# A change to a kernel

A Trainium2 kernel in Tile for eight cores. Each change is traced through the code before it is run; then its result is given, and at the end why.

## The inputs

From the reference program:

~~~python
kernel_name = 'mk_adaln_d1_jaxref_r8_c11021'
~~~

The reference program's inputs, by name, type and shape, before any split over the cores:

~~~text
L0_attn_hidden_states: bfloat16 [16, 256, 128]
L0_attn_Wq: bfloat16 [128, 128]
L0_attn_Wk: bfloat16 [128, 128]
L0_attn_Wv: bfloat16 [128, 128]
L0_attn_Wg: bfloat16 [128, 128]
L0_attn_Wo: bfloat16 [128, 128]
L0_attn_sk_w1: bfloat16 [128, 16]
L0_attn_sk_w2: bfloat16 [16, 256]
L0_attn_sk_b2: bfloat16 [256]
L0_attn_sv_w1: bfloat16 [128, 16]
L0_attn_sv_w2: bfloat16 [16, 256]
L0_attn_sv_b2: bfloat16 [256]
L0_attn_gnorm_w: bfloat16 [32]
L0_ffn_router_ln_w: bfloat16 [128]
L0_ffn_router_ln_b: bfloat16 [128]
L0_ffn_router_w: bfloat16 [128, 8]
L0_ffn_router_b: bfloat16 [8]
L0_ffn_exp_ln_w: bfloat16 [8, 128]
L0_ffn_exp_ln_b: bfloat16 [8, 128]
L0_ffn_w1: bfloat16 [8, 128, 512]
L0_ffn_b1: bfloat16 [8, 512]
L0_ffn_w2: bfloat16 [8, 512, 128]
L0_ffn_b2: bfloat16 [8, 128]
L0_ffn_out_ln_w: bfloat16 [128]
L0_ffn_out_ln_b: bfloat16 [128]
L0_c: bfloat16 [16, 128]
L0_wmod: bfloat16 [128, 768]
~~~

## The kernel

This version passes the check below. Parts that the changes do not touch are left out, as marked.

~~~python
import numpy as np
import ml_dtypes
import concourse.bass as bass
from concourse import mybir
BF = mybir.dt.bfloat16
F32 = mybir.dt.float32
ALU = mybir.AluOpType
AF = mybir.ActivationFunctionType
AX = mybir.AxisListType
ALL = ("core_a", "core_b", "hbm")
GROUPS = [list(range(8))]
EPS = 1e-5
# ... lines 13 to 32 left out
def kernel(tc, ins, outs):
    nc = tc.nc
    with nc.allow_low_precision(reason="bf16 matmul operands"):
        _body(tc, nc, {k.replace("L0_", ""): v[(slice(None),) * len(v.shape)] for k, v in ins.items()}, outs[0][:, :, :])
def _body(tc, nc, I, out):
    V, S, G, T, SP = nc.vector, nc.scalar, nc.gpsimd, nc.tensor, nc.sync
    consts = nc.inline_tensor(_tables(), name="tabs")
    from contextlib import ExitStack
    with ExitStack() as es:
        W = es.enter_context(tc.tile_pool(name="w", bufs=1))
        P = es.enter_context(tc.tile_pool(name="p", bufs=2))
# ... lines 44 to 46 left out
        def ps_h(name, dt=F32, n=512):
            return PS.tile([128, n], dt, name=name, tag="h", bufs=2)
        def ps_m(name, dt=F32, n=512):
            return PS.tile([128, n], dt, name=name, tag="a1", bufs=3)
        def ps_b(b, name, dt=F32, n=512):
            return PS.tile([128, n], dt, name=name, tag="a%d" % b, bufs=3)
        S.preload_act_table_set("natural_log_exp_and_others")
# ... lines 54 to 59 left out
        trig, tri, ident, ones = tab[:, 0:512], tab[:, 512:640], tab[:, 640:768], tab[:, 768:896]
        wmod = W.tile([128, 768], BF, name="wmod")
        lw1 = W.tile([128, 32], BF, name="lw1")
        lw2 = W.tile([32, 512], BF, name="lw2")
        b2bc = W.tile([128, 512], BF, name="b2bc")
        wts = {n: W.tile([128, 128], BF, name=n) for n in ("Wq", "Wk", "Wo")}
        vgw = W.tile([128, 256], BF, name="vgw")
        w1raw = W.tile([128, 512], BF, name="w1raw")
        b1row = W.tile([1, 512], BF, name="b1row")
        wr = W.tile([128, 8], BF, name="wr")
        brow = W.tile([1, 8], BF, name="brow")
        b2e = W.tile([8, 128], BF, name="b2e")
# ... lines 72 to 74 left out
        x2 = W.tile([128, 4, 128], BF, name="x2")
        warm = W.tile([128, 512], BF, name="warm")
        V.memset(warm[:].bitcast(F32), 0.0)
        V.memset(lw2[:], 0.0)
        SP.dma_start(x[:], xsrc.rearrange("b (j p) d -> p (b j) d", p=128))
        S.dma_start(Rc[:], I["c"])
        S.dma_start(tab[:, 512:896], consts[:, 512:896])
        SP.dma_start(wmod[:], I["wmod"])
        SP.dma_start(wts["Wk"][:], I["attn_Wk"])
        S.dma_start(wts["Wq"][:], I["attn_Wq"])
        SP.dma_start(lw1[:, 0:16], I["attn_sk_w1"])
        SP.dma_start(lw1[:, 16:32], I["attn_sv_w1"])
        S.dma_start(tab[:, 0:512], consts[:, 0:512])
        SP.dma_start(lw2[0:16, 0:256], I["attn_sk_w2"])
        SP.dma_start(lw2[16:32, 256:512], I["attn_sv_w2"])
        SP.dma_start(b2bc[:, 0:256], I["attn_sk_b2"].unsqueeze(0).broadcast_to([128, 256]))
        SP.dma_start(b2bc[:, 256:512], I["attn_sv_b2"].unsqueeze(0).broadcast_to([128, 256]))
        SP.dma_start(vgw[:, 0:128], I["attn_Wv"])
        SP.dma_start(vgw[:, 128:256], I["attn_Wg"])
        G.dma_start(Re[0:1, :], I["ffn_exp_ln_w"])
        G.dma_start(Re[1:2, :], I["ffn_exp_ln_b"])
        G.dma_start(w1raw[:], I["ffn_w1"][0])
        G.dma_start(b1row[:], I["ffn_b1"])
        G.dma_start(R[0:1, :].rearrange("a (r i) -> a r i", r=4), I["attn_gnorm_w"].unsqueeze(0).unsqueeze(0).broadcast_to([1, 4, 32]))
        G.dma_start(R[1:2, :], I["ffn_router_ln_w"].unsqueeze(0))
        G.dma_start(R[2:3, :], I["ffn_router_ln_b"].unsqueeze(0))
        SP.dma_start(wr[:], I["ffn_router_w"])
        SP.dma_start(brow[:], I["ffn_router_b"].unsqueeze(0))
        SP.dma_start(wts["Wo"][:], I["attn_Wo"])
        SP.dma_start(x2[:].rearrange("p (b j) d -> p b (j d)", b=2), xsrc.rearrange("b (p j) d -> p b (j d)", p=128))
        SP.dma_start(olnw[:], I["ffn_out_ln_w"].unsqueeze(0).broadcast_to([128, 128]))
        SP.dma_start(olnb[:], I["ffn_out_ln_b"].unsqueeze(0).broadcast_to([128, 128]))
        SP.dma_start(b2e[:], I["ffn_b2"])
        w2src = I["ffn_w2"].rearrange("e (p c) h -> p e (c h)", c=4)
        w2v = w2[:].rearrange("p e c h -> p e (c h)")
        SP.dma_start(w2v[:, 0:4, :], w2src[:, 0:4, :])
        SP.dma_start(w2v[:, 4:8, :], w2src[:, 4:8, :])
        epsc = W.tile([128, 1], F32, name="epsc")
        V.memset(epsc[:], EPS)
        onec = W.tile([128, 1], F32, name="onec")
        V.memset(onec[:], 1.0)
        mhalf = W.tile([128, 8], F32, name="mhalf")
        V.memset(mhalf[:], -0.5)
        o128 = W.tile([128, 128], BF, name="o128")
        V.memset(o128[:], 1.0 / 128)
        kz = W.tile([128, 2, 4, 256], BF, name="kz")
        V.memset(kz[:].bitcast(F32), 0.0)
        wvz = W.tile([128, 4, 512], BF, name="wvz")
        V.memset(wvz[:].bitcast(F32), 0.0)
        def warmup(n):
# ... lines 125 to 136 stand in the diff
            return S.activation(dst, l[:], AF.Exp, scale=-0.5)
        def rsqrt_pool(dst, var, nm, n):
            l = P.tile([128, n], F32, name="ve_" + nm)
            V.tensor_scalar(l[:], var, EPS, None, ALU.add)
            G.tensor_tensor(dst, l[:], mhalf[:, 0:n], ALU.pow)
        warmup(8)
        st1 = W.tile([128, 4, 6], F32, name="st1")
        mv1 = W.tile([128, 4, 2], F32, name="mv1")
        for j in range(4):
            V.bn_stats(st1[:, j, :], x[:, j, :])
        for j in range(4):
            V.bn_aggr(mv1[:, j, :], st1[:, j, :])
        colp = ps_h("colp")
        T.matmul(colp[:, 0:2], Rc[:], ident[0:2, 0:2], start=True, stop=True)
# ... lines 151 to 153 left out
        rsqrt_act(rs1[:], mv1[:, :, 1], "rs1", 4)
        ec = W.tile([128, 2], F32, name="ec")
        S.activation(ec[:], ccol[:], AF.Exp, scale=-1.0)
        V.tensor_scalar(ec[:], ec[:], 1.0, None, ALU.add)
        rc = W.tile([128, 2], F32, name="rc")
        V.reciprocal(rc[:], ec[:])
        sc = W.tile([128, 2], BF, name="sc")
        V.tensor_tensor(sc[:], ccol[:], rc[:], ALU.mult)
        xh = W.tile([128, 4, 128], BF, name="xh")
        for j in range(4):
            V.tensor_scalar(xh[:, j, :], x[:, j, :], mv1[:, j, 0:1], rs1[:, j : j + 1], ALU.subtract, ALU.mult)
        modp = ps_h("modp")
        for m in range(2):
            T.matmul(modp[:, 2 * m : 2 * m + 2], wmod[:, 128 * m : 128 * m + 128], sc[:], start=True, stop=True)
# ... lines 168 to 170 left out
        V.tensor_scalar(ca[:], modp[:, 2:4], 1.0, None, ALU.add)
        hT = W.tile([128, 512], BF, name="hT")
        for b in range(2):
            xT = ps_b(b, "xT", BF)
            for j in range(2):
                T.transpose(xT[:, 128 * j : 128 * j + 128], xh[:, 2 * b + j, :], ident)
            hs = hT[:, 256 * b : 256 * b + 256]
            if b == 0:
                S.activation(hs, xT[:, 0:256], AF.Identity, bias=sa[:, b : b + 1], scale=ca[:, b : b + 1])
            else:
                V.tensor_scalar(hs, xT[:, 0:256], ca[:, b : b + 1], sa[:, b : b + 1], ALU.mult, ALU.add)
        sw = {}
        for n in ("Wk", "Wq"):
            sw[n] = W.tile([128, 128], BF, name=n + "s")
            d = sw[n][:].rearrange("p (h u i) -> p h u i", h=4, u=2)
            s_ = wts[n][:].rearrange("p (h u i) -> p h u i", h=4, u=2)
            G.tensor_copy(d[:, :, 0, :], s_[:, :, 1, :])
            G.tensor_copy(d[:, :, 1, :], s_[:, :, 0, :])
        w1Tp = ps_h("w1Tp", BF)
        T.transpose(w1Tp[0:32, 0:128], lw1[:], ident)
        w1T = W.tile([32, 128], BF, name="w1T")
        V.tensor_copy(w1T[:], w1Tp[0:32, 0:128])
        wskvp = ps_h("wskvp")
        T.matmul(wskvp[:], w1T[:], lw2[:], start=True, stop=True)
        wskv = W.tile([128, 512], BF, name="wskv")
        S.copy(wskv[:], wskvp[:])
# ... lines 197 to 229 stand in the diff
        w1a = W.tile([128, 8, 512], BF, name="w1a")
        modb = W.tile([128, 2, 4, 128], F32, name="modb")
        gg = W.tile([128, 2, 2, 128], F32, name="gg")
        wob = W.tile([128, 2, 128], BF, name="wob")
        oA = W.tile([128, 2, 128], F32, name="oA")
        oB = W.tile([128, 2, 128], F32, name="oB")
        xB = W.tile([128, 4, 128], F32, name="xB")
# ... lines 237 to 291 stand in the diff
            lo = P.tile([128, 2, 128], F32, name="glo" + nm)
            G.tensor_scalar(lo[:], src, -0.25, None, ALU.min)
            ge = P.tile([128, 2, 128], F32, name="gge" + nm)
            G.tensor_scalar(ge[:], src, 0.0, None, ALU.is_ge)
# ... lines 296 to 319 stand in the diff
                G.tensor_tensor(oA[:, b, :], olnw[:], gg[:, b, 1, :], ALU.mult)
# ... lines 321 to 335 stand in the diff
            V.tensor_copy(rb[:], rbp[:, 0:8])
            V.tensor_tensor(rb[:], rb[:], rbp[:, 8:16], ALU.add)
        x1 = W.tile([128, 4, 128], F32, name="x1")
        xhT = W.tile([128, 4, 128], BF, name="xhT")
        wgt = W.tile([128, 4, 8], F32, name="wgt")
        acc = W.tile([128, 4, 128], F32, name="acc")
# ... lines 342 to 560 stand in the diff
        for b in range(2):
            j0 = 2 * b
            xs = slice(j0, j0 + 2)
            rhs = xhT[:, xs, :]
            has = {}
            def first(e):
                ha = has[e] = P.tile([128, 4, 256], BF, name="ha", bufs=6)
                for cp in range(2):
                    hp = ps_b(1 if (b == 1 and e % 2 and e > 2) else 0, "hp")
                    for c in range(2):
                        T.matmul(hp[:, 256 * c : 256 * c + 256], w1a[:, e, 128 * (2 * cp + c) : 128 * (2 * cp + c) + 128], rhs, start=True, stop=True)
                    gelu_set(S.activation(ha[:, 2 * cp : 2 * cp + 2, :], hp[:].rearrange("p (c t) -> p c t", c=2), AF.Gelu))
            def second(e):
                ep = ps_h("ep")
# ... lines 575 to 577 left out
                for j in range(2):
                    V.scalar_tensor_tensor(acc[:, j0 + j, :], ep[:, 128 * j : 128 * j + 128], wgt[:, j0 + j, e : e + 1], acc[:, j0 + j, :], ALU.mult, ALU.add)
            first(0)
            for e in range(8):
                if e < 7:
                    first(e + 1)
# ... lines 584 to 586 left out
            for j in range(2):
                V.bn_stats(st4[:, j, :], acc[:, j0 + j, :])
                V.bn_aggr(mv4[:, j, :], st4[:, j, :])
            ve = P.tile([128, 2], F32, name="ve")
            V.tensor_scalar(ve[:], mv4[:, :, 1], EPS, None, ALU.add)
            rs4 = P.tile([128, 2], F32, name="rs4")
            G.tensor_tensor(rs4[:], ve[:], mhalf[:, 0:2], ALU.pow)
            f1 = P.tile([128, 2, 128], F32, name="f1")
            for j in range(2):
                V.scalar_tensor_tensor(f1[:, j, :], acc[:, j0 + j, :], mv4[:, j, 0:1], oA[:, b, :], ALU.subtract, ALU.mult)
                V.scalar_tensor_tensor(fin[:, j0 + j, :], f1[:, j, :], rs4[:, j : j + 1], xB[:, j0 + j, :], ALU.mult, ALU.add)
        with tc.collective(replica_groups=GROUPS, shared_outs=[every[:]], sems=2) as cc:
            for b in range(2):
                xs = slice(2 * b, 2 * b + 2)
                inc = cc.remote_dma_broadcast_einops(
                    every[:, :, xs, :].rearrange("p r j d -> p r (j d)"),
                    fin[:, xs, :].rearrange("p j d -> p (j d)"),
                    remote_sem=cc.sems[b],
                    repeat="R p f -> S p R f",
                )
                cc.wait_inc(cc.sems[b], inc, acquire=[every[:, :, xs, :]])
# ... lines 608 to 610 left out
~~~

## The check

Each version is built for the chip and then run in the instruction-level simulator with its race detector on. The run must end, and the outputs must be finite and agree with the reference within bounds. A version can fail by a data race, a semaphore race, a deadlock, NaN or inf, wrong values, a read of memory that it has not written, or a refusal by the build. The simulator fills memory that was never written with NaN and refuses most reads of bytes that still belong to an earlier tile. Tile gives a tile its slot at its first write; tiles of one tag take their slots in the order in which the code first writes them, while other ready work may be reordered; a deadlock over slots is found when the kernel is built. The race detector takes semaphore waits and drains, with what follows from them, as order. Queue order serves between TensorE's matmuls and transposes, except in the row-tile case below; on another engine it does not order a compute instruction's write after an earlier compute instruction's read, whatever the distance. It also counts as data races, when nothing orders them, two engines on one PSUM bank and 32-partition quadrant, reads included; two matmuls from different row tiles of one tiling mode into one bank and quadrant; and two Pool instructions in which different Q7 cores both read or both write the same 16 partitions, the cores being counted from each operand's start partition. A wait on an engine's compute instruction covers its earlier compute instructions. Most reads of SBUF or PSUM bytes last written under another tensor's name are refused, padding included.

## Change 1, to the kernel above

~~~diff
--- before.py
+++ after.py
@@ -125,12 +125,6 @@
             wp_ = ps_h("warm")
             for _ in range(n):
                 T.matmul(wp_[:], warm[:, 0:128], warm[:], start=True, stop=True)
-        def keepwarm(n, after):
-            wp_ = ps_h("warm")
-            for i_ in range(n):
-                m_ = T.matmul(wp_[:], warm[:, 0:128], warm[:], start=True, stop=True)
-                if i_ == 0:
-                    tc.add_manual_dep(m_.ins, after.ins.name, mybir.DependencyInfo(mybir.DependencyClass.Sync, mybir.DependencyReason.DATA), reason="clock")
         def rsqrt_act(dst, var, nm, n):
             l = P.tile([128, n], F32, name="ln_" + nm)
             S.activation(l[:], var, AF.Ln, bias=epsc[:])
@@ -197,33 +191,7 @@
         qr = W.tile([128, 2, 256], BF, name="qr")
         wkv = W.tile([128, 4, 512], BF, name="wkv")
         E32P, E32N = float(np.exp(32.0)), float(np.exp(-32.0))
-        def rope(b):
-            hs = hT[:, 256 * b : 256 * b + 256]
-            pr = {}
-            for n in ("Wk", "Wq"):
-                pp = ps_b(b, n + "p")
-                T.matmul(pp[:, 0:256], wts[n][:], hs, start=True, stop=True)
-                T.matmul(pp[:, 256:512], sw[n][:], hs, start=True, stop=True)
-                kk = P.tile([128, 2, 256], BF, name=n + "r")
-                V.tensor_tensor(kk[:], pp[:].rearrange("p (u t) -> p u t", u=2), trig.rearrange("p (u t) -> p u t", u=2), ALU.mult)
-                pr[n] = kk
-            kk = pr["Wk"]
-            for h in range(4):
-                r = slice(32 * h, 32 * h + 32)
-                V.tensor_tensor(kz[r, b, h, :], kk[r, 0, :], kk[r, 1, :], ALU.add)
-            V.tensor_tensor(qr[:, b, :], pr["Wq"][:, 0, :], pr["Wq"][:, 1, :], ALU.add)
-        def slots(b):
-            for j in (2 * b, 2 * b + 1):
-                sp = ps_h("sp")
-                T.matmul(sp[:], hT[:, 128 * j : 128 * j + 128], wskv[:], start=True, stop=False)
-                T.matmul(sp[:], o128[:], b2bc[:], start=False, stop=True)
-                wr_ = P.tile([128, 512], BF, name="wkvr")
-                S.activation(wr_[:], sp[:], AF.Exp)
-                V.tensor_scalar(wkv[:, j, :], wr_[:], E32P, E32N, ALU.min, ALU.max)
-        rope(0)
-        slots(0)
         exps = []
-        lastb0 = []
         col = W.tile([128, 7], F32, name="col")
         vv = W.tile([128, 4, 128], BF, name="vv")
         sg = W.tile([128, 4, 128], BF, name="sg")
@@ -237,55 +205,47 @@
         wrs = W.tile([128, 8], F32, name="wrs")
         rb = W.tile([128, 8], F32, name="rb")
         identf = W.tile([128, 128], F32, name="identf")
-        def bg_columns():
+        def columns():
             colp2 = ps_h("colp2")
             T.matmul(colp2[:, 0:3], R[:], ident[0:3, 0:3], start=True, stop=True)
             for ch in range(2):
                 T.matmul(colp2[:, 5 + ch : 6 + ch], b2bc[:, 256 + 128 * ch : 384 + 128 * ch], o128[:, 0:1], start=True, stop=True)
             V.tensor_copy(col[:, 0:3], colp2[:, 0:3])
             V.tensor_copy(col[:, 5:7], colp2[:, 5:7])
-        def bg_wv():
-            for ch in range(2):
-                sp = ps_h("svT")
-                T.matmul(sp[:], wskv[:, 256 + 128 * ch : 384 + 128 * ch], hT[:], start=True, stop=True)
-                wr_ = P.tile([128, 512], BF, name="wvr")
-                S.activation(wr_[:], sp[:], AF.Exp, bias=col[:, 5 + ch : 6 + ch])
-                for u in range(2):
-                    r = slice(64 * u, 64 * u + 64)
-                    V.tensor_scalar(wvz[r, 2 * ch + u, :], wr_[r, :], E32P, E32N, ALU.min, ALU.max)
-        def bg_w1():
+            V.tensor_scalar(won[:], wts["Wo"][:], col[:, 0:1], None, ALU.mult)
+        wvr = {}
+        def svT(ch):
+            sp = ps_h("svT")
+            T.matmul(sp[:], wskv[:, 256 + 128 * ch : 384 + 128 * ch], hT[:], start=True, stop=True)
+            wvr[ch] = P.tile([128, 512], BF, name="wvr")
+            S.activation(wvr[ch][:], sp[:], AF.Exp, bias=col[:, 5 + ch : 6 + ch])
+        def wvclip(ch):
+            for u in range(2):
+                r = slice(64 * u, 64 * u + 64)
+                V.tensor_scalar(wvz[r, 2 * ch + u, :], wvr[ch][r, :], E32P, E32N, ALU.min, ALU.max)
+        Me = W.tile([128, 128], BF, name="Me")
+        dg = W.tile([128, 128], BF, name="dg")
+        upt = {}
+        def w1col():
             cep = ps_h("cep")
             T.matmul(cep[:, 0:2], Re[:], ident[0:2, 0:2], start=True, stop=True)
             ce = W.tile([128, 2], F32, name="ce")
             V.tensor_copy(ce[:], cep[:, 0:2])
             drow = W.tile([128, 1], F32, name="drow")
             V.tensor_tensor(drow[:], ce[:, 1:2], ce[:, 0:1], ALU.subtract)
-            Me = W.tile([128, 128], BF, name="Me")
+            V.tensor_scalar(dg[:], ident, ce[:, 0:1], None, ALU.mult)
             V.tensor_scalar(Me[:], ones, drow[:], 1.0 / 128, ALU.mult, ALU.mult)
-            dg = W.tile([128, 128], BF, name="dg")
-            V.tensor_scalar(dg[:], ident, ce[:, 0:1], None, ALU.mult)
-            up = ps_h("up")
+        def w1up():
+            up = upt[0] = ps_h("up")
             T.matmul(up[:], dg[:], w1raw[:], start=True, stop=False)
             T.matmul(up[:], Me[:], w1raw[:], start=False, stop=False)
             T.matmul(up[:], o128[0:1, :], b1row[:], start=False, stop=True)
+        def w1send():
             w1own = W.tile([128, 512], BF, name="w1own")
-            S.copy(w1own[:].rearrange("p (c i) -> p i c", c=4), up[:].rearrange("p (i c) -> p i c", c=4))
+            S.copy(w1own[:].rearrange("p (c i) -> p i c", c=4), upt[0][:].rearrange("p (i c) -> p i c", c=4))
             with tc.collective(replica_groups=GROUPS, shared_outs=[w1a[:]], sems=1) as cc:
                 inc = cc.remote_dma_broadcast_einops(w1a[:], w1own[:], remote_sem=cc.sems[0], repeat="R p f -> S p R f")
                 cc.wait_inc(cc.sems[0], inc, acquire=[w1a[:]])
-        def bg_vg(b):
-            vg = ps_h("vg")
-            for j in range(2):
-                T.matmul(vg[:, 256 * j : 256 * j + 256], hT[:, 256 * b + 128 * j : 256 * b + 128 * j + 128], vgw[:], start=True, stop=True)
-            vgv = vg[:].rearrange("p (j u d) -> p j u d", j=2, u=2)
-            S.copy(vv[:, 2 * b : 2 * b + 2, :], vgv[:, :, 0, :])
-            e1 = P.tile([128, 2, 128], F32, name="e1")
-            S.activation(e1[:], vgv[:, :, 1, :], AF.Exp, scale=-1.0)
-            e2 = P.tile([128, 2, 128], F32, name="e2")
-            S.activation(e2[:], e1[:], AF.Ln, bias=onec[:])
-            e3 = P.tile([128, 2, 128], F32, name="e3")
-            exps.append(S.activation(e3[:], e2[:], AF.Exp, scale=-1.0))
-            V.tensor_tensor(sg[:, 2 * b : 2 * b + 2, :], e3[:], vgv[:, :, 1, :], ALU.mult)
         def gate(dst, src, nm):
             hi = P.tile([128, 2, 128], F32, name="ghi" + nm)
             G.tensor_scalar(hi[:], src, 0.25, None, ALU.max)
@@ -296,24 +256,21 @@
             G.tensor_tensor(hi[:], hi[:], lo[:], ALU.subtract)
             G.tensor_tensor(hi[:], hi[:], ge[:], ALU.mult)
             G.tensor_tensor(dst, hi[:], lo[:], ALU.add)
-        scb = W.tile([128, 2, 128], BF, name="scb")
-        def bg_ga():
+        won = W.tile([128, 128], BF, name="won")
+        def mpa():
             mp = ps_h("mpa")
             for b in range(2):
-                V.tensor_scalar(scb[:, b, :], ones, sc[:, b : b + 1], None, ALU.mult)
                 T.matmul(mp[:, 128 * b : 128 * b + 128], scb[:, b, :], wmod[:, 256:384], start=True, stop=True)
             S.copy(modb[:, :, 0, :], mp[:, 0:256].rearrange("p (b d) -> p b d", b=2))
             gate(gg[:, :, 0, :], modb[:, :, 0, :], "a")
-            won = W.tile([128, 128], BF, name="won")
-            V.tensor_scalar(won[:], wts["Wo"][:], col[:, 0:1], None, ALU.mult)
+        def wobs():
             for b in range(2):
                 G.tensor_tensor(wob[:, b, :], won[:], gg[:, b, 0, :], ALU.mult)
-        def bg_mod():
-            for b in range(2):
-                mp = ps_h("mp")
-                T.matmul(mp[:, 0:384], scb[:, b, :], wmod[:, 384:768], start=True, stop=True)
-                S.copy(modb[:, b, 1:4, :], mp[:, 0:384].rearrange("p (k d) -> p k d", k=3))
-                G.tensor_scalar(modb[:, b, 2, :], modb[:, b, 2, :], 1.0, None, ALU.add)
+        def mods(b):
+            mp = ps_h("mp")
+            T.matmul(mp[:, 0:384], scb[:, b, :], wmod[:, 384:768], start=True, stop=True)
+            S.copy(modb[:, b, 1:4, :], mp[:, 0:384].rearrange("p (k d) -> p k d", k=3))
+            G.tensor_scalar(modb[:, b, 2, :], modb[:, b, 2, :], 1.0, None, ALU.add)
         def bg_gb():
             gate(gg[:, :, 1, :], modb[:, :, 3, :], "b")
             for b in range(2):
@@ -321,15 +278,16 @@
                 G.tensor_tensor(oB[:, b, :], olnb[:], gg[:, b, 1, :], ALU.mult)
             for j in range(4):
                 G.tensor_tensor(xB[:, j, :], x1[:, j, :], oB[:, j // 2, :], ALU.add)
-        def bg_router():
+        Mr = W.tile([128, 128], F32, name="Mr")
+        wrf = W.tile([128, 8], F32, name="wrf")
+        def rprep():
             V.tensor_copy(identf[:], ident)
             V.tensor_scalar(wrs[:], wr[:], col[:, 1:2], None, ALU.mult)
             drc = W.tile([128, 1], F32, name="drc")
             V.tensor_tensor(drc[:], col[:, 2:3], col[:, 1:2], ALU.subtract)
-            Mr = W.tile([128, 128], F32, name="Mr")
+            V.tensor_copy(wrf[:], wr[:])
             V.tensor_scalar(Mr[:], ones, drc[:], None, ALU.mult)
-            wrf = W.tile([128, 8], F32, name="wrf")
-            V.tensor_copy(wrf[:], wr[:])
+        def rbias():
             rbp = ps_h("rbp")
             T.matmul(rbp[:, 0:8], Mr[:], wrf[:], start=True, stop=True)
             T.matmul(rbp[:, 8:16], ones[0:1, :], brow[:], start=True, stop=True)
@@ -342,219 +300,320 @@
         triB = tri.unsqueeze(1).broadcast_to([128, 4, 128])
         def v4(t):
             return t[:].rearrange("p (h t) -> p h t", h=4)
+        scb = W.tile([128, 2, 128], BF, name="scb")
         def causal(t_):
             G.affine_select(out=t_[:], in_=t_[:], compare_op=ALU.is_ge, fill=0.0, base=0, pattern=[[0, 4], [1, 128]], channel_multiplier=-1)
         def gelu_set(op_):
             for d_ in exps:
                 tc.add_manual_dep(op_.ins, d_.ins.name, mybir.DependencyInfo(mybir.DependencyClass.NoSync, mybir.DependencyReason.DATA), reason="one table switch")
-        def ps_r(b, name, dt=F32):
-            return ps_b(1, name, dt)
         def attention(b):
-            j0 = 2 * b
-            c0 = 256 * b
-            if b == 1:
-                rope(1)
-                yield
-                slots(1)
-                yield
-            sT = []
-            for nm, so, to in (("d0", 0, 0), ("od", 0, 128), ("d1", 128, 128)):
-                sp = ps_b(b, "sT" + nm)
+            j0, c0 = 2 * b, 256 * b
+            xs = slice(j0, j0 + 2)
+            hs = hT[:, c0 : c0 + 256]
+            f, t = {}, {}
+            def stage(fn):
+                f[fn.__name__] = fn
+                return fn
+            def proj(n):
+                t[n] = pp = ps_b(b, n + "p")
+                T.matmul(pp[:, 0:256], wts[n][:], hs, start=True, stop=True)
+                T.matmul(pp[:, 256:512], sw[n][:], hs, start=True, stop=True)
+            def rope(n):
+                t[n + "r"] = kk = P.tile([128, 2, 256], BF, name=n + "r")
+                V.tensor_tensor(kk[:], t[n][:].rearrange("p (u t) -> p u t", u=2), trig.rearrange("p (u t) -> p u t", u=2), ALU.mult)
+            f["projk"], f["projq"] = (lambda: proj("Wk")), (lambda: proj("Wq"))
+            f["ropek"], f["ropeq"] = (lambda: rope("Wk")), (lambda: rope("Wq"))
+            @stage
+            def kzs():
+                kk, qq = t["Wkr"], t["Wqr"]
                 for h in range(4):
-                    T.matmul(sp[:, 128 * h : 128 * h + 128], kz[:, b, h, so : so + 128], qr[:, b, to : to + 128], start=True, stop=True)
-                sb_ = P.tile([128, 4, 128], BF, name="sT_" + nm)
-                if nm == "od":
-                    S.copy(sb_[:], v4(sp))
-                elif nm == "d1":
-                    S.copy(sb_[:], v4(sp))
-                    causal(sb_)
+                    r = slice(32 * h, 32 * h + 32)
+                    V.tensor_tensor(kz[r, b, h, :], kk[r, 0, :], kk[r, 1, :], ALU.add)
+                V.tensor_tensor(qr[:, b, :], qq[:, 0, :], qq[:, 1, :], ALU.add)
+            def slot(u):
+                j = j0 + u
+                sp = ps_h("sp")
+                T.matmul(sp[:], hT[:, 128 * j : 128 * j + 128], wskv[:], start=True, stop=False)
+                T.matmul(sp[:], o128[:], b2bc[:], start=False, stop=True)
+                t["w%d" % u] = P.tile([128, 512], BF, name="wkvr")
+                S.activation(t["w%d" % u][:], sp[:], AF.Exp)
+            def clip(u):
+                V.tensor_scalar(wkv[:, j0 + u, :], t["w%d" % u][:], E32P, E32N, ALU.min, ALU.max)
+            for u in range(2):
+                f["sp%d" % u], f["clip%d" % u] = (lambda u=u: slot(u)), (lambda u=u: clip(u))
+            @stage
+            def vg():
+                t["vg"] = vg_ = ps_b(1, "vg")
+                for j in range(2):
+                    T.matmul(vg_[:, 256 * j : 256 * j + 256], hT[:, c0 + 128 * j : c0 + 128 * j + 128], vgw[:], start=True, stop=True)
+            def vgv(u):
+                return t["vg"][:].rearrange("p (j u d) -> p j u d", j=2, u=2)[:, :, u, :]
+            @stage
+            def silu1():
+                S.copy(vv[:, xs, :], vgv(0))
+                t["e1"] = P.tile([128, 2, 128], F32, name="e1")
+                S.activation(t["e1"][:], vgv(1), AF.Exp, scale=-1.0)
+            @stage
+            def silu2():
+                t["e2"] = P.tile([128, 2, 128], F32, name="e2")
+                S.activation(t["e2"][:], t["e1"][:], AF.Ln, bias=onec[:])
+            @stage
+            def silu3():
+                t["e3"] = P.tile([128, 2, 128], F32, name="e3")
+                exps.append(S.activation(t["e3"][:], t["e2"][:], AF.Exp, scale=-1.0))
+            @stage
+            def silu4():
+                V.tensor_tensor(sg[:, xs, :], t["e3"][:], vgv(1), ALU.mult)
+            BLK = ((0, 0), (0, 128), (128, 128))
+            def block(kind, i):
+                so, to = BLK[i]
+                t[kind + str(i)] = sp = ps_b(b, "%s%d" % (kind, i))
+                for h in range(4):
+                    if kind == "sT":
+                        T.matmul(sp[:, 128 * h : 128 * h + 128], kz[:, b, h, so : so + 128], qr[:, b, to : to + 128], start=True, stop=True)
+                    else:
+                        T.matmul(sp[:, 128 * h : 128 * h + 128], wvz[:, h, c0 + so : c0 + so + 128], t["pzT"][:, h // 2, to : to + 128], start=True, stop=True)
+            def masked(kind, i):
+                sb_ = t[kind + "b%d" % i] = P.tile([128, 4, 128], BF, name="%sb%d" % (kind, i))
+                if i == 1 or (i == 2 and b == 1):
+                    S.copy(sb_[:], v4(t[kind + str(i)]))
+                    if i == 2:
+                        causal(sb_)
                 else:
-                    V.tensor_tensor(sb_[:], v4(sp), triB, ALU.mult)
-                sT.append(sb_)
-            yield
-            def recip_cumsum(u, dt):
-                zp = ps_b(b, "zp")
+                    V.tensor_tensor(sb_[:], v4(t[kind + str(i)]), triB, ALU.mult)
+            for i in range(3):
+                f["sT%d" % i], f["m%d" % i] = (lambda i=i: block("sT", i)), (lambda i=i: masked("sT", i))
+                f["aT%d" % i], f["n%d" % i] = (lambda i=i: block("aT", i)), (lambda i=i: masked("aT", i))
+            def cum(u):
+                zp = t["zp%d" % u] = ps_h("zp")
                 k0, k1 = wkv[:, j0, 256 * u : 256 * u + 256], wkv[:, j0 + 1, 256 * u : 256 * u + 256]
                 T.matmul(zp[:, 0:256], tri, k0, start=True, stop=True)
                 T.matmul(zp[:, 256:512], ones, k0, start=True, stop=False)
                 T.matmul(zp[:, 256:512], tri, k1, start=False, stop=True)
-                lz = P.tile([128, 2, 256], F32, name="lz%d" % u)
-                S.activation(lz[:], zp[:].rearrange("p (j m) -> p j m", j=2), AF.Ln)
-                rz = P.tile([128, 2, 256], dt, name="rz%d" % u)
-                exps.append(S.activation(rz[:], lz[:], AF.Exp, scale=-1.0))
-                return rz
-            rzk = recip_cumsum(0, F32)
-            yield
-            lp = ps_b(b, "lp")
-            for h in range(4):
-                T.matmul(lp[:, 64 * h : 64 * h + 64], sT[0][:, h, :], wkv[:, j0, 64 * h : 64 * h + 64], start=True, stop=True)
-            for h in range(4):
-                o_ = lp[:, 256 + 64 * h : 256 + 64 * h + 64]
-                T.matmul(o_, sT[1][:, h, :], wkv[:, j0, 64 * h : 64 * h + 64], start=True, stop=False)
-                T.matmul(o_, sT[2][:, h, :], wkv[:, j0 + 1, 64 * h : 64 * h + 64], start=False, stop=True)
-            lg = P.tile([128, 2, 256], F32, name="lg")
-            V.tensor_tensor(lg[:], lp[:].rearrange("p (j m) -> p j m", j=2), rzk[:], ALU.mult)
-            lgv = lg[:].rearrange("p j (h m) -> p (j h) m", h=4)
-            rzv = recip_cumsum(1, BF)
-            yield
-            mx = P.tile([128, 8], F32, name="mx")
-            V.tensor_reduce(mx[:], lgv, AX.X, ALU.max)
-            ls = P.tile([128, 8, 64], F32, name="ls")
-            V.tensor_tensor(ls[:], lgv, mx[:].unsqueeze(2).broadcast_to([128, 8, 64]), ALU.subtract)
-            pe = P.tile([128, 8, 64], BF, name="pe")
-            exps.append(S.activation(pe[:], ls[:], AF.Exp, scale=float(32.0**-0.5)))
-            yield
-            pz = P.tile([128, 2, 256], BF, name="pz")
-            V.tensor_tensor(pz[:], pe[:].rearrange("p (j h) m -> p j (h m)", j=2), rzv[:], ALU.mult)
-            yield
-            ptp = ps_b(b, "ptp", BF)
-            for ch in range(2):
-                for j in range(2):
-                    T.transpose(ptp[:, 256 * ch + 128 * j : 256 * ch + 128 * j + 128], pz[:, j, 128 * ch : 128 * ch + 128], ident)
-            pzT = P.tile([128, 2, 256], BF, name="pzT")
-            S.copy(pzT[:], ptp[:].rearrange("p (c t) -> p c t", c=2))
-            yield
-            aT = []
-            for nm, so, to in (("d0", 0, 0), ("od", 0, 128), ("d1", 128, 128)):
-                ap_ = ps_b(b, "aT" + nm)
+            def lnz(u):
+                t["lz%d" % u] = P.tile([128, 2, 256], F32, name="lz%d" % u)
+                S.activation(t["lz%d" % u][:], t["zp%d" % u][:].rearrange("p (j m) -> p j m", j=2), AF.Ln)
+            def rcz(u):
+                t["rz%d" % u] = P.tile([128, 2, 256], BF if u else F32, name="rz%d" % u)
+                exps.append(S.activation(t["rz%d" % u][:], t["lz%d" % u][:], AF.Exp, scale=-1.0))
+            for u in range(2):
+                f["cum%d" % u], f["lnz%d" % u], f["rcz%d" % u] = (lambda u=u: cum(u)), (lambda u=u: lnz(u)), (lambda u=u: rcz(u))
+            @stage
+            def lp():
+                t["lp"] = lp_ = ps_b(b, "lp")
                 for h in range(4):
-                    T.matmul(ap_[:, 128 * h : 128 * h + 128], wvz[:, h, c0 + so : c0 + so + 128], pzT[:, h // 2, to : to + 128], start=True, stop=True)
-                ab = P.tile([128, 4, 128], BF, name="aT_" + nm)
-                if nm == "od":
-                    S.copy(ab[:], v4(ap_))
-                elif nm == "d1":
-                    S.copy(ab[:], v4(ap_))
-                    causal(ab)
+                    T.matmul(lp_[:, 64 * h : 64 * h + 64], t["sTb0"][:, h, :], wkv[:, j0, 64 * h : 64 * h + 64], start=True, stop=True)
+                for h in range(4):
+                    o_ = lp_[:, 256 + 64 * h : 256 + 64 * h + 64]
+                    T.matmul(o_, t["sTb1"][:, h, :], wkv[:, j0, 64 * h : 64 * h + 64], start=True, stop=False)
+                    T.matmul(o_, t["sTb2"][:, h, :], wkv[:, j0 + 1, 64 * h : 64 * h + 64], start=False, stop=True)
+            @stage
+            def lg():
+                t["lg"] = P.tile([128, 2, 256], F32, name="lg")
+                V.tensor_tensor(t["lg"][:], t["lp"][:].rearrange("p (j m) -> p j m", j=2), t["rz0"][:], ALU.mult)
+            @stage
+            def mx():
+                t["lgv"] = t["lg"][:].rearrange("p j (h m) -> p (j h) m", h=4)
+                t["mx"] = P.tile([128, 8], F32, name="mx")
+                V.tensor_reduce(t["mx"][:], t["lgv"], AX.X, ALU.max)
+            @stage
+            def ls():
+                t["ls"] = P.tile([128, 8, 64], F32, name="ls")
+                V.tensor_tensor(t["ls"][:], t["lgv"], t["mx"][:].unsqueeze(2).broadcast_to([128, 8, 64]), ALU.subtract)
+            @stage
+            def pe():
+                t["pe"] = P.tile([128, 8, 64], BF, name="pe")
+                exps.append(S.activation(t["pe"][:], t["ls"][:], AF.Exp, scale=float(32.0**-0.5)))
+            @stage
+            def pz():
+                t["pz"] = P.tile([128, 2, 256], BF, name="pz")
+                V.tensor_tensor(t["pz"][:], t["pe"][:].rearrange("p (j h) m -> p j (h m)", j=2), t["rz1"][:], ALU.mult)
+            @stage
+            def sm():
+                sm_ = P.tile([128, 8], F32, name="sm")
+                V.tensor_reduce(sm_[:], t["pe"][:], AX.X, ALU.add)
+                t["es2"] = P.tile([128, 8], F32, name="es2")
+                V.scalar_tensor_tensor(t["es2"][:], sm_[:], EPS, sm_[:], ALU.mult, ALU.mult)
+            @stage
+            def ptp():
+                t["ptp"] = ptp_ = ps_b(b, "ptp", BF)
+                for ch in range(2):
+                    for j in range(2):
+                        T.transpose(ptp_[:, 256 * ch + 128 * j : 256 * ch + 128 * j + 128], t["pz"][:, j, 128 * ch : 128 * ch + 128], ident)
+            @stage
+            def pzT():
+                t["pzT"] = P.tile([128, 2, 256], BF, name="pzT")
+                S.copy(t["pzT"][:], t["ptp"][:].rearrange("p (c t) -> p c t", c=2))
+            @stage
+            def op():
+                t["op"] = op_ = ps_b(b, "op")
+                for h in range(4):
+                    T.matmul(op_[:, 32 * h : 32 * h + 32], t["aTb0"][:, h, :], vv[:, j0, 32 * h : 32 * h + 32], start=True, stop=True)
+                for h in range(4):
+                    o_ = op_[:, 128 + 32 * h : 160 + 32 * h]
+                    T.matmul(o_, t["aTb1"][:, h, :], vv[:, j0, 32 * h : 32 * h + 32], start=True, stop=False)
+                    T.matmul(o_, t["aTb2"][:, h, :], vv[:, j0 + 1, 32 * h : 32 * h + 32], start=False, stop=True)
+            @stage
+            def sq():
+                t["sq"] = P.tile([128, 256], F32, name="sq")
+                S.activation(t["sq"][:], t["op"][:, 0:256], AF.Square)
+            @stage
+            def ss():
+                ss_ = P.tile([128, 8], F32, name="ss")
+                V.tensor_reduce(ss_[:], t["sq"][:].rearrange("p (g d) -> p g d", g=8), AX.X, ALU.add)
+                t["sv"] = P.tile([128, 8], F32, name="sv_")
+                V.scalar_tensor_tensor(t["sv"][:], ss_[:], 1.0 / 32, t["es2"][:], ALU.mult, ALU.add)
+            @stage
+            def rso():
+                t["rso"] = P.tile([128, 8], F32, name="rso")
+                if b == 0:
+                    lnv = P.tile([128, 8], F32, name="lnv")
+                    S.activation(lnv[:], t["sv"][:], AF.Ln)
+                    exps.append(S.activation(t["rso"][:], lnv[:], AF.Exp, scale=-0.5))
                 else:
-                    V.tensor_tensor(ab[:], v4(ap_), triB, ALU.mult)
-                aT.append(ab)
-            yield
-            sm = P.tile([128, 8], F32, name="sm")
-            V.tensor_reduce(sm[:], pe[:], AX.X, ALU.add)
-            es2 = P.tile([128, 8], F32, name="es2")
-            V.scalar_tensor_tensor(es2[:], sm[:], EPS, sm[:], ALU.mult, ALU.mult)
-            op = ps_b(b, "op")
-            for h in range(4):
-                T.matmul(op[:, 32 * h : 32 * h + 32], aT[0][:, h, :], vv[:, j0, 32 * h : 32 * h + 32], start=True, stop=True)
-            for h in range(4):
-                o_ = op[:, 128 + 32 * h : 160 + 32 * h]
-                T.matmul(o_, aT[1][:, h, :], vv[:, j0, 32 * h : 32 * h + 32], start=True, stop=False)
-                T.matmul(o_, aT[2][:, h, :], vv[:, j0 + 1, 32 * h : 32 * h + 32], start=False, stop=True)
-            sq = P.tile([128, 256], F32, name="sq")
-            S.activation(sq[:], op[:, 0:256], AF.Square)
-            ss = P.tile([128, 8], F32, name="ss")
-            ssi = V.tensor_reduce(ss[:], sq[:].rearrange("p (g d) -> p g d", g=8), AX.X, ALU.add)
-            if b == 1:
-                tc.add_manual_dep(ssi.ins, lastb0[0].ins.name, mybir.DependencyInfo(mybir.DependencyClass.NoSync, mybir.DependencyReason.DATA), reason="first batch first")
-            sv_ = P.tile([128, 8], F32, name="sv_")
-            V.scalar_tensor_tensor(sv_[:], ss[:], 1.0 / 32, es2[:], ALU.mult, ALU.add)
-            rso = P.tile([128, 8], F32, name="rso")
-            if b == 0:
-                lnv = P.tile([128, 8], F32, name="lnv")
-                S.activation(lnv[:], sv_[:], AF.Ln)
-                exps.append(S.activation(rso[:], lnv[:], AF.Exp, scale=-0.5))
-            else:
-                G.tensor_tensor(rso[:], sv_[:], mhalf[:], ALU.pow)
-            yield
-            on = P.tile([128, 8, 32], BF, name="on")
-            V.tensor_tensor(on[:], op[:, 0:256].rearrange("p (g d) -> p g d", g=8), rso[:].unsqueeze(2).broadcast_to([128, 8, 32]), ALU.mult)
-            og = P.tile([128, 2, 128], BF, name="og")
-            V.tensor_tensor(og[:], on[:].rearrange("p (j h) d -> p j (h d)", j=2), sg[:, j0 : j0 + 2, :], ALU.mult)
-            yield
-            otp = ps_b(b, "otp", BF)
-            for j in range(2):
-                T.transpose(otp[:, 128 * j : 128 * j + 128], og[:, j, :], ident)
-            oT = P.tile([128, 256], BF, name="oT")
-            S.copy(oT[:], otp[:, 0:256])
-            yield
-            yp = ps_b(b, "yp")
-            for j in range(2):
-                T.matmul(yp[:, 128 * j : 128 * j + 128], oT[:].rearrange("p (t j) -> p j t", j=2)[:, j, :], wob[:, b, :], start=True, stop=True)
-            xs = slice(j0, j0 + 2)
-            x1i = V.tensor_tensor(x1[:, xs, :], yp[:, 0:256].rearrange("p (j d) -> p j d", j=2), x2[:, xs, :], ALU.add)
-            if b == 0:
-                keepwarm(6, x1i)
-            yield
-            st2 = P.tile([128, 2, 6], F32, name="st2")
-            mv2 = P.tile([128, 2, 2], F32, name="mv2")
-            for j in range(2):
-                V.bn_stats(st2[:, j, :], x1[:, j0 + j, :])
-                V.bn_aggr(mv2[:, j, :], st2[:, j, :])
-            rs2 = P.tile([128, 2], F32, name="rs2")
-            (rsqrt_act if b == 0 else rsqrt_pool)(rs2[:], mv2[:, :, 1], "rs2", 2)
-            yield
-            h2 = P.tile([128, 2, 128], F32, name="h2")
-            h3 = P.tile([128, 2, 128], F32, name="h3")
-            st3 = P.tile([128, 2, 6], F32, name="st3")
-            mv3 = P.tile([128, 2, 2], F32, name="mv3")
-            for j in range(2):
-                V.scalar_tensor_tensor(h2[:, j, :], x1[:, j0 + j, :], mv2[:, j, 0:1], modb[:, b, 2, :], ALU.subtract, ALU.mult)
-                h3i = V.scalar_tensor_tensor(h3[:, j, :], h2[:, j, :], rs2[:, j : j + 1], modb[:, b, 1, :], ALU.mult, ALU.add)
-                V.bn_stats(st3[:, j, :], h3[:, j, :])
-                V.bn_aggr(mv3[:, j, :], st3[:, j, :])
-            if b == 0:
-                keepwarm(6, h3i)
-            rs3 = P.tile([128, 2], F32, name="rs3")
-            re_ = (rsqrt_act if b == 0 else rsqrt_pool)(rs3[:], mv3[:, :, 1], "rs3", 2)
-            yield
-            if b == 0:
-                exps.append(re_)
-            nb = P.tile([128, 2], F32, name="nb")
-            V.tensor_tensor(nb[:], mv3[:, :, 0], rs3[:], ALU.mult)
-            V.tensor_scalar(nb[:], nb[:], -1.0, 1.0, ALU.mult, ALU.add)
-            x3 = P.tile([128, 2, 128], F32, name="x3")
-            x3p = ps_b(b, "x3p", F32, 512)
-            for j in range(2):
-                x3i = V.tensor_scalar(x3[:, j, :], h3[:, j, :], rs3[:, j : j + 1], nb[:, j : j + 1], ALU.mult, ALU.add)
-                T.transpose(x3p[:, 128 * j : 128 * j + 128], x3[:, j, :], identf[:])
-            S.copy(xhT[:, xs, :], x3p[:, 0:256].rearrange("p (j t) -> p j t", j=2))
-            yield
-            if b == 0:
-                lastb0.append(x3i)
-            xrT = P.tile([128, 2, 128], F32, name="xrT")
-            V.tensor_copy(xrT[:], x3p[:, 0:256].rearrange("p (j t) -> p j t", j=2))
-            rp = ps_r(b, "rp")
-            for j in range(2):
-                T.matmul(rp[:, 8 * j : 8 * j + 8], xrT[:, j, :], wrs[:], start=True, stop=True)
-            rl = P.tile([128, 2, 8], F32, name="rl")
-            V.tensor_tensor(rl[:], rp[:, 0:16].rearrange("p (j e) -> p j e", j=2), rb[:].unsqueeze(1).broadcast_to([128, 2, 8]), ALU.add)
-            yield
-            m8 = P.tile([128, 2, 8], F32, name="m8")
-            for j in range(2):
-                V.max(m8[:, j, :], rl[:, j, :])
-            dm = P.tile([128, 2, 1], F32, name="dm")
-            V.tensor_tensor(dm[:], m8[:, :, 0:1], m8[:, :, 1:2], ALU.subtract)
-            th = P.tile([128, 2, 1], F32, name="th")
-            gelu_set(S.activation(th[:], dm[:], AF.Tanh, scale=0.5))
-            yield
-            wlo = P.tile([128, 2], F32, name="wlo")
-            V.tensor_scalar(wlo[:], th[:, :, 0], -0.5, 0.5, ALU.mult, ALU.add)
-            whi = P.tile([128, 2, 8], F32, name="whi")
-            for j in range(2):
-                V.tensor_scalar(whi[:, j, :], rl[:, j, :], m8[:, j, 0:1], th[:, j, :], ALU.is_ge, ALU.mult)
-                V.tensor_scalar(wgt[:, j0 + j, :], rl[:, j, :], m8[:, j, 1:2], wlo[:, j : j + 1], ALU.is_ge, ALU.mult)
-            V.tensor_tensor(wgt[:, xs, :], wgt[:, xs, :], whi[:], ALU.add)
-            yield
-            wb = P.tile([128, 2, 8], BF, name="wb")
-            V.tensor_copy(wb[:], wgt[:, xs, :])
-            wtp = ps_r(b, "wtp", BF)
-            for j in range(2):
-                T.transpose(wtp[0:8, 128 * j : 128 * j + 128], wb[:, j, :], ident)
-            wT = P.tile([8, 256], BF, name="wT")
-            V.tensor_copy(wT[:], wtp[0:8, 0:256])
-            bp = ps_r(b, "bp")
-            for j in range(2):
-                T.matmul(bp[:, 128 * j : 128 * j + 128], wT[:, 128 * j : 128 * j + 128], b2e[:], start=True, stop=True)
-            V.tensor_copy(acc[:, xs, :], bp[:, 0:256].rearrange("p (j d) -> p j d", j=2))
-            yield
-        gens = [attention(0), attention(1)]
-        bg = {0: [bg_w1], 1: [bg_columns], 2: [bg_wv], 4: [bg_ga], 5: [lambda: bg_vg(0)], 7: [lambda: bg_vg(1)], 8: [bg_mod], 9: [bg_router]}
-        for step in range(64):
-            for f_ in bg.get(step, ()):
-                f_()
-            next(gens[0], None)
-            if step >= 6:
-                next(gens[1], None)
+                    G.tensor_tensor(t["rso"][:], t["sv"][:], mhalf[:], ALU.pow)
+            @stage
+            def on():
+                t["on"] = P.tile([128, 8, 32], BF, name="on")
+                V.tensor_tensor(t["on"][:], t["op"][:, 0:256].rearrange("p (g d) -> p g d", g=8), t["rso"][:].unsqueeze(2).broadcast_to([128, 8, 32]), ALU.mult)
+            @stage
+            def og():
+                t["og"] = P.tile([128, 2, 128], BF, name="og")
+                V.tensor_tensor(t["og"][:], t["on"][:].rearrange("p (j h) d -> p j (h d)", j=2), sg[:, xs, :], ALU.mult)
+            @stage
+            def otp():
+                t["otp"] = ps_b(b, "otp", BF)
+                for j in range(2):
+                    T.transpose(t["otp"][:, 128 * j : 128 * j + 128], t["og"][:, j, :], ident)
+            @stage
+            def oT():
+                t["oT"] = P.tile([128, 256], BF, name="oT")
+                S.copy(t["oT"][:], t["otp"][:, 0:256])
+            @stage
+            def yp():
+                t["yp"] = ps_b(b, "yp")
+                for j in range(2):
+                    T.matmul(t["yp"][:, 128 * j : 128 * j + 128], t["oT"][:].rearrange("p (t j) -> p j t", j=2)[:, j, :], wob[:, b, :], start=True, stop=True)
+            @stage
+            def x1s():
+                V.tensor_tensor(x1[:, xs, :], t["yp"][:, 0:256].rearrange("p (j d) -> p j d", j=2), x2[:, xs, :], ALU.add)
+            @stage
+            def bn2():
+                st2 = P.tile([128, 2, 6], F32, name="st2")
+                t["mv2"] = P.tile([128, 2, 2], F32, name="mv2")
+                for j in range(2):
+                    V.bn_stats(st2[:, j, :], x1[:, j0 + j, :])
+                for j in range(2):
+                    V.bn_aggr(t["mv2"][:, j, :], st2[:, j, :])
+            @stage
+            def rs2():
+                t["rs2"] = P.tile([128, 2], F32, name="rs2")
+                (rsqrt_act if b == 0 else rsqrt_pool)(t["rs2"][:], t["mv2"][:, :, 1], "rs2", 2)
+            @stage
+            def h2():
+                t["h2"] = P.tile([128, 2, 128], F32, name="h2")
+                for j in range(2):
+                    V.scalar_tensor_tensor(t["h2"][:, j, :], x1[:, j0 + j, :], t["mv2"][:, j, 0:1], modb[:, b, 2, :], ALU.subtract, ALU.mult)
+            @stage
+            def h3():
+                t["h3"] = P.tile([128, 2, 128], F32, name="h3")
+                for j in range(2):
+                    V.scalar_tensor_tensor(t["h3"][:, j, :], t["h2"][:, j, :], t["rs2"][:, j : j + 1], modb[:, b, 1, :], ALU.mult, ALU.add)
+            @stage
+            def bn3():
+                st3 = P.tile([128, 2, 6], F32, name="st3")
+                t["mv3"] = P.tile([128, 2, 2], F32, name="mv3")
+                for j in range(2):
+                    V.bn_stats(st3[:, j, :], t["h3"][:, j, :])
+                for j in range(2):
+                    V.bn_aggr(t["mv3"][:, j, :], st3[:, j, :])
+            @stage
+            def rs3():
+                t["rs3"] = P.tile([128, 2], F32, name="rs3")
+                r_ = (rsqrt_act if b == 0 else rsqrt_pool)(t["rs3"][:], t["mv3"][:, :, 1], "rs3", 2)
+                if b == 0:
+                    exps.append(r_)
+            @stage
+            def x3():
+                nb = P.tile([128, 2], F32, name="nb")
+                V.tensor_tensor(nb[:], t["mv3"][:, :, 0], t["rs3"][:], ALU.mult)
+                V.tensor_scalar(nb[:], nb[:], -1.0, 1.0, ALU.mult, ALU.add)
+                x3_ = P.tile([128, 2, 128], F32, name="x3")
+                t["x3p"] = ps_b(b, "x3p", F32, 512)
+                for j in range(2):
+                    V.tensor_scalar(x3_[:, j, :], t["h3"][:, j, :], t["rs3"][:, j : j + 1], nb[:, j : j + 1], ALU.mult, ALU.add)
+                    T.transpose(t["x3p"][:, 128 * j : 128 * j + 128], x3_[:, j, :], identf[:])
+            @stage
+            def xhTs():
+                S.copy(xhT[:, xs, :], t["x3p"][:, 0:256].rearrange("p (j t) -> p j t", j=2))
+            @stage
+            def router1():
+                xrT = P.tile([128, 2, 128], F32, name="xrT")
+                V.tensor_copy(xrT[:], t["x3p"][:, 0:256].rearrange("p (j t) -> p j t", j=2))
+                rp = ps_b(1, "rp")
+                for j in range(2):
+                    T.matmul(rp[:, 8 * j : 8 * j + 8], xrT[:, j, :], wrs[:], start=True, stop=True)
+                t["rl"] = P.tile([128, 2, 8], F32, name="rl")
+                V.tensor_tensor(t["rl"][:], rp[:, 0:16].rearrange("p (j e) -> p j e", j=2), rb[:].unsqueeze(1).broadcast_to([128, 2, 8]), ALU.add)
+            @stage
+            def router2():
+                t["m8"] = m8 = P.tile([128, 2, 8], F32, name="m8")
+                for j in range(2):
+                    V.max(m8[:, j, :], t["rl"][:, j, :])
+                dm = P.tile([128, 2, 1], F32, name="dm")
+                V.tensor_tensor(dm[:], m8[:, :, 0:1], m8[:, :, 1:2], ALU.subtract)
+                t["th"] = P.tile([128, 2, 1], F32, name="th")
+                gelu_set(S.activation(t["th"][:], dm[:], AF.Tanh, scale=0.5))
+            @stage
+            def router3():
+                wlo = P.tile([128, 2], F32, name="wlo")
+                V.tensor_scalar(wlo[:], t["th"][:, :, 0], -0.5, 0.5, ALU.mult, ALU.add)
+                whi = P.tile([128, 2, 8], F32, name="whi")
+                for j in range(2):
+                    V.tensor_scalar(whi[:, j, :], t["rl"][:, j, :], t["m8"][:, j, 0:1], t["th"][:, j, :], ALU.is_ge, ALU.mult)
+                    V.tensor_scalar(wgt[:, j0 + j, :], t["rl"][:, j, :], t["m8"][:, j, 1:2], wlo[:, j : j + 1], ALU.is_ge, ALU.mult)
+                V.tensor_tensor(wgt[:, xs, :], wgt[:, xs, :], whi[:], ALU.add)
+            @stage
+            def bias2():
+                wb = P.tile([128, 2, 8], BF, name="wb")
+                V.tensor_copy(wb[:], wgt[:, xs, :])
+                wtp = ps_b(1, "wtp", BF)
+                for j in range(2):
+                    T.transpose(wtp[0:8, 128 * j : 128 * j + 128], wb[:, j, :], ident)
+                wT = P.tile([8, 256], BF, name="wT")
+                V.tensor_copy(wT[:], wtp[0:8, 0:256])
+                bp = ps_b(1, "bp")
+                for j in range(2):
+                    T.matmul(bp[:, 128 * j : 128 * j + 128], wT[:, 128 * j : 128 * j + 128], b2e[:], start=True, stop=True)
+                V.tensor_copy(acc[:, xs, :], bp[:, 0:256].rearrange("p (j d) -> p j d", j=2))
+            return f
+        A, B = attention(0), attention(1)
+        def run(seq):
+            for n in seq.split():
+                if n[0] == "+":
+                    eval(n[1:], {}, calls)
+                else:
+                    (A if n[0] == "0" else B)[n[1:]]()
+        def keepwarm(n):
+            wp_ = ps_h("warm")
+            for _ in range(n):
+                T.matmul(wp_[:], warm[:, 0:128], warm[:], start=True, stop=True)
+        calls = dict(columns=columns, svT=svT, wvclip=wvclip, w1col=w1col, w1up=w1up, w1send=w1send, mpa=mpa, wobs=wobs, mods=mods, rprep=rprep, rbias=rbias, keepwarm=keepwarm)
+        V.tensor_scalar(scb[:, 0, :], ones, sc[:, 0:1], None, ALU.mult)
+        V.tensor_scalar(scb[:, 1, :], ones, sc[:, 1:2], None, ALU.mult)
+        ET = mybir.EngineType
+        with tc.manual_schedule(engines={ET.PE, ET.Activation, ET.DVE}):
+            run(
+                "0projk 0projq +mpa() 0ropek 0sp0 0sp1 0ropeq 1projk 0vg 0silu1 1projq 0kzs 0clip0 0clip1 0silu2 0silu3 0sT0 0m0 0sT1 0m1"
+                " 0cum0 0sT2 0m2 0lnz0 0rcz0 +w1col() +columns() 1ropek 0lp +w1up() 0lg +svT(0) 0mx +svT(1) 0cum1 0ls 0lnz1 0rcz1 +wvclip(0) +wvclip(1)"
+                " 0pe 0pz 1sp0 1sp1 1ropeq 0ptp 0pzT 0sm 0aT0 0n0 0aT1 0n1 0aT2 0n2 +w1send() 1kzs 0op 0sq 1sT0 1sT1"
+                " 1sT2 0ss 0rso 1clip0 1clip1 0silu4 1m1 +wobs() 0on 0og 0otp 1m0 0oT 0yp 1cum0 1m2 1lnz0 +mods(0) +rprep() 0x1s"
+                " 1lp 1rcz0 +keepwarm(4) 0bn2 0rs2 0h2 0h3 +rbias() 0bn3 1vg 1silu1 0rs3 1lg 1silu2 1silu3 1cum1 1lnz1 1rcz1 0x3 0xhTs"
+                " 1mx 1ls 1pe"
+            )
+        run("+mods(1)")
+        for n in "0router1 0router2 0router3 0bias2 1pz 1ptp 1pzT 1aT0 1aT1 1aT2 1n0 1n1 1n2 1sm 1op 1sq 1ss 1rso 1silu4 1on 1og 1otp 1oT 1yp 1x1s 1bn2 1rs2 1h2 1h3 1bn3 1rs3 1x3 1xhTs 1router1 1router2 1router3 1bias2".split():
+            (A if n[0] == "0" else B)[n[1:]]()
         bg_gb()
         fin = W.tile([128, 4, 128], BF, name="fin")
         every = W.tile([128, 8, 4, 128], BF, name="every")
~~~

### Trace

1. Hunks, in diff order.
 - `keepwarm(n, after)` goes. A new `keepwarm(n)` writes a tag-"h" bank with no manual dep.
 - Outer `rope`, `slots` and `lastb0` go, with the "first batch first" dep.
 - `bg_columns`, `bg_wv` and `bg_w1` split into `columns`, `svT`, `wvclip`, `w1col`, `w1up`, `w1send`. `bg_vg` moves into `attention` and goes from tag "h" to "a1".
 - `bg_ga` and `bg_mod` become `mpa`, `wobs`, `mods`. `won` and `scb` move.
 - `bg_router` becomes `rprep` and `rbias`.
 - `attention` becomes named stages. `zp` moves from "a0"/"a1" to "h". The batch-0 d1 mask becomes a multiply by `triB`.
 - A string, split by `run`, orders PE, Activation and DVE under `tc.manual_schedule`. A free tail follows.

2. Do all names resolve? `run` splits on blanks, so "0sp0" calls `A["sp0"]` and "+svT(0)" is evaluated in `calls`, which holds `columns` through `keepwarm`. `won` is a closure variable assigned before the first `run`, and `scb` is written by two `V.tensor_scalar` calls before the block. Keys such as "sT0" and "sTb0" differ. Lambdas bind `u=u` and `i=i`. No printed line still uses `ps_r` or `lastb0`.

3. Is each value produced before it is read? Batch 0:
 - 0kzs follows 0ropek and 0ropeq; 0cum0 follows 0clip0 and 0clip1.
 - 0lg follows 0rcz0; 0pz follows 0rcz1.
 - `+columns()` writes `col[:, 5:7]` before svT(0); wvclip(0) and wvclip(1) precede 0aT0.
 - 0sm gives `es2` before 0ss; 0silu4 gives `sg` before 0og.
 - `+wobs()` precedes 0yp; `+mods(0)` precedes 0h2; `+rprep()` writes `identf` before 0x3; `+rbias()` writes `rb` before 0router1.

 Batch 1: 1ropeq comes before 1kzs. 1m0, 1m1 and 1m2 all come before 1lp, 1rcz0 before 1lg, 1rcz1 before the tail's 1pz, 1sm before 1ss, 1silu4 before 1og. `mods(1)` precedes 1h2. No read comes early.

4. Does the mask change alter values? `sTb` is laid out [source, head, target]. `causal` keeps target minus source >= 0. `triB` is the same `tri` that the passing code multiplied onto the d0 block, also a diagonal block. The d1 block at (128, 128) needs the same triangle, so values agree.

5. Do the "h" tag's two slots suffice? `up` is written at w1up and read only in w1send, so it holds one slot meanwhile. PE then writes svT(0), svT(1), 0cum1, 1sp0, 1sp1 through the other slot. Their readers on Activation come in the same order: Exp, Exp, Ln of lz1, then after 0pe two Exps. 0pe needs 0ls on DVE, which needs 0lg and 0mx and nothing later on PE. Next, 0pzT waits for 0ptp, which needs 0pz on DVE after 0pe. The w1send copy follows 0n1 on Activation, and its input is complete. No cycle; later "h" tiles (1cum0, mp, warm, rbp, 1cum1) have immediate readers, or none in warm's case.

6. Tag "a0", three slots. The order is Wkp, Wqp, sT0, sT1, sT2, lp, ptp, aT0, aT1, aT2, op, otp, yp, x3p. The tile three back from lp is sT0, read by 0m0; from ptp it is sT1, read by 0m1; from aT2 it is ptp, read by 0pzT. op follows aT0's reader 0n0; x3p reuses op, last read by 0on. All of those readers come earlier in the string.

7. Tag "a1", three slots: 1projk, 0vg, 1projq fill them. `vg` stays live until 0silu4. 1ropek and 1ropeq free the two projection banks, which 1sT0 and 1sT1 take. 1sT2 then finds `vg`, 1sT0 and 1sT1 all unread: 0silu4, 1m1 and 1m0 stand after it in the string. Is this a deadlock?

8. It depends on whether a cycle closes across the engine queues. PE stands at 1sT2. DVE's entries after 1kzs are 0ss, 1clip0, 1clip1, 0silu4. 0ss needs 0sq, which needs 0op, before 1sT0 on PE. The clips need the Exps of 1sp0 and 1sp1, already issued on PE. 0silu4 reads `e3`, made far earlier. So DVE reaches 0silu4 without 1sT2 and frees `vg`. Activation, after 0sq, does 0rso (needs 0ss) and then 1m1, which reads 1sT1, also without 1sT2. Either release lets PE go on. The listed engines are separate in-order queues, and the release comes from another queue, so the wait can be met. Were the string enforced as one global order over all three engines, it could not; the printed `engines={ET.PE, ET.Activation, ET.DVE}` reads as an order per engine, and the Trainium skill's overview page says each engine has its own instruction stream. This remains the riskiest place.

9. Beyond it: PE goes to 0otp (needs 0og on DVE, after 0silu4), 0yp, 1cum0, mods, 1lp. Activation's 0oT needs 0otp; 1m2 needs 1sT2, earlier on PE. DVE's 0x1s needs 0yp. 1lp takes a bank freed by 1m1 or 1m0. 0rs2 waits on 0bn2, 0h3 on 0rs2, 0rs3 on 0bn3, 1silu1 on 1vg, 0x3 on 0rs3. Each points to an earlier item; PE's rbias, 1vg and 1cum1 precede the x3 transposes. No loop.

10. The tail is not under the manual order. vg1 is held until 1silu4, leaving two "a1" slots for rp, wtp, bp, ptp, aT0, aT1. aT2 may wait on 1n0 or 1silu4; neither needs aT2, so ready work can free a slot.

11. "p" tags with `bufs=2`: "wkvr" has four tiles, and the 1sp0 and 1sp1 Exps reuse slots read by 0clip0 and 0clip1. The other stage tags have at most two tiles, one per batch, or two `wvr`. Sizes barely change.

12. PSUM conflicts: `vg` is read by Activation in silu1 and DVE in silu4, and x3p by `S.copy` and `V.tensor_copy`. The PSUM page says two engines' reads of one bank and quadrant collide. Each pair is on one tile, where Tile tracks same-bank accesses and serializes them. Pool ops touch only SBUF (`modb`, `won`, `gg`, `sb_`).

13. The removed manual deps were NoSync ordering or clock warming; the data edges remain. `gelu_set` still sees every `exps` entry, since all are appended inside the block before 0router2. The `w1send` collective body is unchanged, and its wait covers `w1a` before `first(0)`; what it emits inside the manual block is not printed.

14. Weighing: no wrong value, early read or unordered pair was found. The riskiest new access is 1sT2's claim on a third "a1" bank, closed by 0silu4 on DVE, which depends on nothing after 1sT2. The forecast is a pass, with deadlock the main alternative.

Verdict before the run: it passes the check (chance of passing: 70 in 100).

### Result

The version passed the check.

## Why change 1 passed

A near version read memory that it had not written, or went out of bounds:

~~~text
concourse.bass_interp.WorkerFailure: Worker process crashed during simulation: 1 (exit code 1), 2 (exit code 1), 3 (exit code 1), 4 (exit code 1), 5 (exit code 1), 6 (exit code 1), 7 (exit code 1), 8 (exit code 1)
Worker 1 raised RuntimeError: Attempt to read data for sbuf tensor modb_247 (id: 57) accessed memory that's uninitialized
(The other workers' errors are in this exception's `raised`, and on stderr.)
~~~

From that version to this one:

~~~diff
--- before.py
+++ after.py
@@ -612,7 +612,7 @@
                 " 1mx 1ls 1pe"
             )
+        run("+mods(1)")
         for n in "0router1 0router2 0router3 0bias2 1pz 1ptp 1pzT 1aT0 1aT1 1aT2 1n0 1n1 1n2 1sm 1op 1sq 1ss 1rso 1silu4 1on 1og 1otp 1oT 1yp 1x1s 1bn2 1rs2 1h2 1h3 1bn3 1rs3 1x3 1xhTs 1router1 1router2 1router3 1bias2".split():
             (A if n[0] == "0" else B)[n[1:]]()
-        run("+mods(1)")
         bg_gb()
         fin = W.tile([128, 4, 128], BF, name="fin")
~~~

The easiest break is the order in which code is traced for batch 1's scale and shift. The stage `h2` reads `modb[:, b, 2, :]` and `h3` reads `modb[:, b, 1, :]`; for `b = 1` only `mods(1)` writes them, by `S.copy(modb[:, b, 1:4, :], ...)` and the Pool add on slice 2.

The deciding rule comes from the code and the message together: Tile takes its dependencies from the accesses in the order the code makes them, so a read written before its producer gets no wait for it and meets unwritten bytes. Here `run("+mods(1)")` stands before the tail loop, ahead of "1h2" and "1h3".

The near version differs only in that line, which came after the loop. Slices 1 and 2 of batch 1's half of `modb` were then unwritten when read (`mpa` writes only slice 0). All eight workers crashed; the one error printed, worker 1's, says "sbuf tensor modb_247 ... uninitialized". The message names no instruction; the reader is likely `1h2`, the first stage in the tail to read one of those slices. A later write cannot repair it.

In the kernel before the change, `bg_mod` filled slices 1 to 3 of both halves at step 8, before batch 1 reached its `h2` code.

The bank order also holds: 1sT2's wait for a third "a1" bank is met by `0silu4` or `1m1`, which need nothing later on PE. That the order holds per engine fits the successful build.

On a chip. No chip run of this version is shown, and a pass in the simulator leaves that open.

The trace in hindsight. The forecast was right. Step 3 decided it with "`mods(1)` precedes 1h2": the printed `run("+mods(1)")` stands before the tail loop that contains 1h2, which is exactly what the near version lacked. Step 14 ranked the 1sT2 bank claim as the riskiest access, while the near version broke on the `modb` order.

Step 8 leaned on a reading of `tc.manual_schedule` as one order per engine, whose builder code is not printed. Step 13 noted that what the collective emits inside the manual block is not printed. The passing run settles both doubts for this version: no slot deadlock was found, and the collective inside the block was accepted.

To carry over. When a monolithic body is split into named stages called from an order string, list for each stage the tiles and slices it reads and check that the writer's call stands earlier in the code, across the scheduled block and the free tail alike.
